# A change to a kernel

A Trainium2 kernel in raw Bass. Each change is traced through the code before it is run; then its result is given, and at the end why.

## The inputs

From the reference program:

~~~python
kernel_name = 'mk_seq_postln_d2_jaxref_r8_2ad373'
~~~

The reference program's inputs, by name, type and shape:

~~~text
L0_attn_x: float32 [1, 1024, 256]
L0_attn_Wq: float32 [16, 256, 16]
L0_attn_bq: float32 [16, 16]
L0_attn_Wk: float32 [16, 256, 16]
L0_attn_bk: float32 [16, 16]
L0_attn_Wv: float32 [16, 256, 16]
L0_attn_bv: float32 [16, 16]
L0_attn_Wo: float32 [256, 256]
L0_attn_bo: float32 [256]
L0_ffn_w_router: float32 [8, 256]
L0_ffn_wg: float32 [8, 128, 256]
L0_ffn_wu: float32 [8, 128, 256]
L0_ffn_wd: float32 [8, 256, 128]
L0_ffn_sw_gate: float32 [512, 256]
L0_ffn_sw_up: float32 [512, 256]
L0_ffn_sw_down: float32 [256, 512]
L0_ffn_gate_w: float32 [1, 256]
L1_attn_wq: float32 [256, 256]
L1_attn_wk: float32 [256, 256]
L1_attn_wv: float32 [256, 256]
L1_attn_wo: float32 [256, 256]
L1_ffn_Wg: float32 [256, 4]
L1_ffn_bg: float32 [4]
L1_ffn_W1: float32 [4, 256, 1024]
L1_ffn_W2: float32 [4, 1024, 256]
~~~

## The kernel

This version passes the check below. Parts that the changes do not touch are left out, as marked.

~~~python
from contextlib import ExitStack
import numpy as np
import concourse.bass as bass
from concourse import mybir
F32 = mybir.dt.float32
F32R = mybir.dt.float32r
BF16 = mybir.dt.bfloat16
U32 = mybir.dt.uint32
ALU = mybir.AluOpType
ACT = mybir.ActivationFunctionType
AX = mybir.AxisListType
P = 128
T = 1024
D = 256
H = 16
HD = D // H
NT = T // P
KD = D // P
HALF = 512
# ... lines 20 to 30 left out
C_ID, C_CM, C_CMT, C_T8, C_T4, C_IOTA, C_SLOT, C_TRI, C_TOK, C_REV, C_END = 0, 128, 256, 384, 448, 464, 720, 722, 850, 858, 866
ROWS = 3 * HD
SIDE = P // 2
# ... lines 34 to 41 stand in the diff
class Semaphores(ExitStack):
    def __init__(self, nc):
        super().__init__()
        self.nc, self.numbers = nc, []
    def __call__(self, name):
        sem = self.enter_context(self.nc.semaphore(name))
# ... lines 48 to 63 left out
def load_and_split(nc, mem, dram):
    with ExitStack() as ctx:
        sem = lambda name: mem["semaphore"](name)
        x_raw = ctx.enter_context(nc.sbuf_tensor("x_raw", [P, KD, T], F32))
        w_raw = ctx.enter_context(nc.sbuf_tensor("w_raw", [P, 4, KD * D], F32))
        consts_in, x_in, w_in = sem("consts_in"), [sem("x0_in"), sem("x1_in")], [sem("w0_in"), sem("w1_in")]
# ... lines 70 to 73 left out
        def _(sp):
            for k in range(KD):
                sp.dma_start(x_raw[:, k, :], dram["x_t"][:, k, :]).then_inc(x_in[k], 16)
# ... lines 77 to 79 left out
            sp.dma_start(mem["bias_qk"][:, :], dram["bias_qk"]).then_inc(rest_in, 16)
# ... lines 81 to 85 left out
        def _(act):
            for k in range(KD):
                act.wait_ge(x_in[k], 16)
                act.activation(mem["xt_h"][:, k, :], x_raw[:, k, :], ACT.Copy).then_inc(x_high, 1)
            for n in range(2):
                w = slice(2 * n, 2 * n + 2)
                act.wait_ge(w_in[n], 16)
                act.activation(mem["wa_h"][:, w, :], w_raw[:, w, :], ACT.Copy).then_inc(w_high, 1)
# ... lines 94 to 100 left out
        def _(dve):
            dve.memset(mem["v_ones"][:, :, :, HD:2 * HD], 1.0).then_inc(preset, 1)
# ... lines 103 to 105 left out
            for k in range(KD):
                dve.wait_ge(x_high, k + 1)
                dve.tensor_tensor(mem["xt_l"][:, k, :], x_raw[:, k, :], mem["xt_h"][:, k, :].bitcast(F32),
                                  ALU.subtract).then_inc(low_done, 1)
            for n in range(2):
                w = slice(2 * n, 2 * n + 2)
                dve.wait_ge(w_high, n + 1)
                dve.tensor_tensor(mem["wa_l"][:, w, :], w_raw[:, w, :], mem["wa_h"][:, w, :].bitcast(F32),
                                  ALU.subtract).then_inc(low_done, 1)
            dve.wait_ge(consts_in, 16)
            dve.tensor_copy(mem["wide_mask"][:, T - P:T], mem["consts"][:, C_CM:C_CMT]).then_inc(low_done, 1)
def attention(nc, mem, dram, layer):
    causal, rope = layer == 0, layer == 1
    ps = mem["ps"]
    units = [(t, m, n) for m in range(KD) for t in "qk" for n in range(2)]
# ... lines 121 to 144 left out
    with ExitStack() as ctx:
        sem = lambda name: mem["semaphore"](f"{name}_{layer}")
        sb = lambda name, shape, dt=F32: ctx.enter_context(nc.sbuf_tensor(f"{name}_{layer}", shape, dt))
        probs = sb("probs", [P, 4, T])
        part_rows = sb("part_rows", [P, 8, T], F32R)
# ... lines 150 to 157 stand in the diff
        max_rows, first_exp = sb("max_rows", [P, 2, 32]), sb("first_exp", [P, 1])
        sums, turned_sums, own = (sb(name, [P, 2, T // QUADS]) for name in ("sums", "turned_sums", "own"))
        own_parts = sb("own_parts", [P, 2, 2, T // QUADS], F32R)
        shared_sums = sb("shared_sums", [P, H // KD * T // P])
        unit_ready, unit_out, high_ready = sem("unit_ready"), sem("unit_out"), sem("high_ready")
        low_ready = [sem("low_ready0"), sem("low_ready1")]
        rope_step = sem("rope_step")
        late_ready, late_out, late_step, late_turned = sem("late_ready"), sem("late_out"), sem("late_step"), sem("late_turned")
        v_ready, v_out = sem("v_ready"), sem("v_out")
# ... lines 167 to 172 left out
        sums_written, row_written = (mem["pool_done"][n][layer] for n in ("sums_written", "row_written"))
        stored = [mem["pool_done"][n][layer] for n in ("y_stored0", "y_stored1")]
        group_in, group_done = [sem("group0_in"), sem("group1_in")], sem("group_done")
        group_out, inverse_in = [sem("group0_out"), sem("group1_out")], [sem("inverse0_in"), sem("inverse1_in")]
# ... lines 177 to 183 stand in the diff
        block = ctx.enter_context(nc.Block())
        def bank(b, a=0, n=HALF):
            return ps[:, b * HALF + a:b * HALF + a + n]
# ... lines 187 to 192 left out
        def part(u, low):
            t, m, n = units[u]
            return 4 * m + (2 * low if t == "q" else 3 - 2 * low)
# ... lines 196 to 198 left out
        def store_heads(queue, h, transfers, signal, count):
            rows = slice(h % 8 * HD, (h % 8 + 1) * HD)
            queue.wait_ge(signal, count)
            for c in transfers:
                dst = part_rows[rows, 2:4, :].bitcast(F32).rearrange("p l (i c x) -> p c l i x", c=QUADS, x=STRIP)[:, c, :, :, :]
# ... lines 204 to 210 stand in the diff
            return 5 + (half + 1) * (3 + causal)
        def by_strips(a):
# ... lines 213 to 216 left out
        def _(sp):
            def load_stacks(h):
                rows, g = slice(h % 8 * HD, (h % 8 + 1) * HD), h // 8 * 2
                four = part_rows[rows, 2 * g:2 * g + 4, :].bitcast(F32)
                crossed, plain = slice(0, 2 * HD), slice(2 * HD, ROWS)
                for into, src in ((crossed, four.rearrange("d (r c) t -> d r (c t)", c=2)), (plain, four[:, 0:4:3, :])):
                    sp.dma_start(stacks(h, into).bitcast(F32), src).then_inc(loaded[h % 4], 16)
            def load_max(h):
                sp.wait_ge(max_ready, h + 1)
# ... lines 226 to 238 stand in the diff
            def group_flat(g):
                heads = slice(GROUPS[g][0], GROUPS[g][1])
                return dram["sum_rows"][heads].rearrange("h t -> (h t)").rearrange("(p x) -> p x", x=64)
            def read_group(g):
                sp.wait_ge(row_written, 16 * GROUPS[g][1])
# ... lines 244 to 247 left out
            def spread_group(g):
                sp.wait_ge(group_out[g], 16)
                for h in range(*GROUPS[g]):
                    rows = slice(h % 8 * HD, (h % 8 + 1) * HD)
                    sp.dma_start(inverse[rows, g, :], dram["sum_rows"][h:h + 1].broadcast_to([HD, T])).then_inc(inverse_in[g], 16)
            for h in range(H):
                if h + 4 < H:
                    sp.wait_ge(st_ready, st_number((h + 1) * NT))
# ... lines 256 to 263 stand in the diff
                    write_group(0)
                if h == 12:
# ... lines 266 to 269 left out
            store_heads(sp, H - 2, range(QUADS), own_step, 5)
# ... lines 271 to 279 left out
        def _(pe):
            def unit(u):
                t, m, n = units[u]
                if u >= 4:
                    pe.wait_ge(unit_out, u - 3)
                cols = slice(n * HALF, (n + 1) * HALF)
                for r, name in enumerate([t, t + "p"][:1 + rope]):
                    for k in range(KD):
                        w = slice(k * D + m * P, k * D + (m + 1) * P)
                        mm = product(pe, bank(2 * (u % 4) + r),
                                     (mem["wa_h"][:, w_at[name], w], mem["wa_l"][:, w_at[name], w]),
                                     (mem["xt_h"][:, k, cols], mem["xt_l"][:, k, cols]), k == 0, k == KD - 1)
                mm.then_inc(unit_ready, 1)
            def late_products(u, r, k):
# ... lines 294 to 312 stand in the diff
                    toks, w = slice(t * P, (t + 1) * P), slice(k * D, (k + 1) * D)
                    mm = product(pe, bank(t % 2, 0, D), (mem["xt_h"][:, k, toks], mem["xt_l"][:, k, toks]),
# ... lines 315 to 331 left out
            def idle_scores(s, n):
                h, qt = s // NT, query_tile(s)
                if n < len(pieces(0, keys_end(qt))):
# ... lines 335 to 337 left out
                    pe.wait_ge(scores_free, min(last_in_banks(s), H * NT))
# ... lines 339 to 342 left out
            def transposed_scores(t, n):
                h, kt, at = t // NT, t % NT, st_number(t) + n
                if n >= len(st_pieces(t)):
                    return
                a, b = st_pieces(t)[n]
                if kt == 0 and n == 0:
# ... lines 349 to 356 stand in the diff
                h, kt = t // NT, t % NT
# ... lines 358 to 365 stand in the diff
                for c in range(QUADS):
                    out = bank(7, h % 2 * (T // QUADS) + first * STRIP, (NT - first) * STRIP)
                    cols = probs[:, t % 4, :].rearrange("p (i c x) -> p c i x", c=QUADS, x=STRIP)[:, c, first:, :]
                    mm = pe.matmul(out[c * 2 * HD:(c + 1) * 2 * HD, :], v_ones[:, h, kt, :], cols,
                                   start=kt == 0, stop=True, skip_group_check=True)
                if kt == NT - 1:
# ... lines 372 to 388 stand in the diff
            for t in range(H * NT):
                for n in range(2):
                    transposed_scores(t, n)
                    if t + LEAD < H * NT:
                        scores(t + LEAD, n)
                    elif causal and t + LEAD <= LAST_IDLE:
# ... lines 395 to 397 left out
            for t in range(H * NT, H * NT + NT):
# ... lines 399 to 413 left out
            for half in range(2):
                tiles = range(4 * half, 4 * half + 4)
                for t in tiles if rope else range(NT * half, NT):
# ... lines 417 to 423 left out
                for t in tiles:
                    project_last(t)
# ... lines 426 to 440 stand in the diff
                    v_to_sbuf(s + EARLY_V[layer])
# ... lines 442 to 450 stand in the diff
                               ).then_inc(high_ready, 1)
            if rope:
                late_to_sbuf(4)
                late_to_sbuf(5)
                late_high(4)
                late_to_sbuf(6)
# ... lines 457 to 462 stand in the diff
                    act.wait_ge(st_ready, at + 1)
                    act.activation(probs[:, t % 4, a:b], bank(at % 3, 0, b - a), ACT.Exp).then_inc(exp_done, 1)
            def take_sums(h):
                act.wait_ge(pv_ready, h + 1)
                if h >= 2:
                    act.wait_ge(sums_written, 16 * (h - 1))
# ... lines 469 to 476 stand in the diff
                    late_high(7)
                if t % NT == 1 and t > NT:
                    take_sums(t // NT - 1)
            if causal:
                act.wait_ge(x_in, 16)
                act.wait_ge(banks_free, 1)
                for n in range(4):
                    act.activation(bank(3 + n), mem["x"][:, 2 * n:2 * n + 2, :].rearrange("p t d -> p (t d)"), ACT.Copy).then_inc(seeded, 1)
# ... lines 485 to 494 stand in the diff
            def write_row(h):
                pool.wait_ge(sums_out, h + 1)
                pool.dma_start(dram["sum_rows"][h].rearrange("(c x) -> c x", c=QUADS), sums[HD:P:2 * HD, h % 2, :]
                               ).then_inc(row_written, 16)
            def load_sums(h):
                pool.wait_ge(sums_written, 16 * (h + 1))
                src = dram["head_sums"][h].rearrange("(c n d) x -> n d c x", c=QUADS, d=HD)
                dst = y_raw[h % 8 * HD:(h % 8 + 1) * HD, h // 8, :].rearrange("p (c x) -> p c x", c=QUADS)
                pool.dma_start(dst, src[0]).then_inc(stored[h // 8], 16)
            def split_max(h):
                high, low = mem["max_parts"][:, 0:NT], mem["max_parts"][:, NT:2 * NT]
# ... lines 506 to 508 left out
                pool.tensor_copy(high, row_max[:, h % 2, :]).then_inc(max_high, 1)
                pool.wait_ge(max_high, h + 1)
# ... lines 511 to 527 stand in the diff
                split_max(0)
                turn_late(5)
                late_low(4)
                turn_late(6)
                split_max(1)
                late_low(5)
                turn_late(7)
# ... lines 535 to 543 stand in the diff
                    split_max(h + 1)
                if causal:
                    pool.wait_ge(exp_done, st_number(t) + 1)
                    block_of = probs[:, t % 4, kt * P:(kt + 1) * P]
                    pool.affine_select(block_of, block_of, [[1, P]], ALU.is_ge, 0.0, base=0, channel_multiplier=-1).then_inc(masked, 1)
                if h and kt == 2 and h < H - 1:
# ... lines 550 to 556 stand in the diff
            def unit_to_flat(u):
                t, m, n = units[u]
                dve.wait_ge(unit_ready, u + 1)
                if u >= 2:
                    dve.wait_ge(low_ready[(u - 2) // 4], (u - 2) % 4 + 1)
                src, dst = bank(2 * (u % 4)), flat[:, u % 2, :]
                scale = HD ** -0.5 if t == "q" else 1.0
                if not rope:
                    bias = mem["bias_qk"][:, 2 * (t == "k") + m:2 * (t == "k") + m + 1]
# ... lines 566 to 573 stand in the diff
                                             in1=tables[:, 1, cols], op0=ALU.mult, op1=ALU.mult
                                             ).then_inc(rope_step, 1)
                    dve.wait_ge(rope_step, 2 * u + 2)
                    dve.tensor_tensor(dst, dst, turned[:, u % 2, :], ALU.add).then_inc(unit_out, 1)
            def tile_max(s):
# ... lines 579 to 581 left out
                if causal:
# ... lines 583 to 592 left out
                dve.transpose(max_rows[:, h % 2, :], mem["max_parts"][:, :].bitcast(F32)).then_inc(max_ready, 1)
            def unit_low(u):
# ... lines 595 to 606 stand in the diff
                dve.reciprocal(shared_sums[rows, :], shared_sums[rows, :]).then_inc(group_done, 1)
            for h in range(H):
# ... lines 609 to 616 left out
            turn_max(H - 1)
            def group(g, rows):
                dve.wait_ge(stored[g], 16 * (rows.stop // HD))
                dve.wait_ge(inverse_in[g], 16 * (rows.stop // HD))
# ... lines 621 to 624 left out
            def split(high, low, src, bias, high_done, count, low_done):
                if rope:
                    dve.tensor_copy(high, src).then_inc(high_done, 1)
                    dve.wait_ge(high_done, count)
                    dve.tensor_tensor(low, src, high.bitcast(F32), ALU.subtract).then_inc(low_done, 1)
                else:
                    dve.tensor_scalar(high, src, bias, None, ALU.add).then_inc(high_done, 1)
# ... lines 632 to 634 left out
            def own_head(h, src, count, cols):
                n = h % 2
                dve.stream_shuffle(turned_sums[:, n, cols], src[:, cols], [HD + i % HD for i in range(2 * HD)]).then_inc(own_step, 1)
                dve.wait_ge(own_step, count + 1)
                dve.reciprocal(turned_sums[:, n, cols], turned_sums[:, n, cols]).then_inc(own_step, 1)
                dve.wait_ge(own_step, count + 2)
                dve.tensor_tensor(own[:, n, cols], src[:, cols], turned_sums[:, n, cols], ALU.mult).then_inc(own_step, 1)
                if h == H - 1:
                    if not rope:
                        dve.wait_ge(own_step, count + 3)
                        dve.tensor_scalar(own[:, n, cols], own[:, n, cols], mem["bias_v"][:, KD + n:KD + n + 1], None, ALU.add).then_inc(own_step, 1)
# ... lines 646 to 653 left out
            dve.wait_ge(sums_out, H - 1)
            own_head(H - 2, sums[:, (H - 2) % 2, :], 0, slice(0, T // QUADS))
            group(1, slice(0, P - 2 * HD))
            dve.wait_ge(pv_ready, H)
# ... lines 658 to 675 left out
class NormStage:
    def __init__(self, nc, ctx, mem, name, first_bank=4, last=False, source=None, invert_after=4):
        self.mem, self.last, self.count, self.first_bank = mem, last, 0, first_bank
        self.invert_after = invert_after
        self.source = source or (lambda t: mem["x"][:, t, :])
        sb = lambda n, shape: ctx.enter_context(nc.sbuf_tensor(f"{n}_{name}", shape, F32))
        sem = lambda n: mem["semaphore"](f"{n}_{name}")
# ... lines 683 to 687 left out
        self.turned, self.high, self.low = sem("x_turned"), sem("xt_high"), sem("xt_low")
# ... lines 689 to 692 left out
    def bank(self, n):
        return self.mem["ps"][:, (self.first_bank + n) * HALF:(self.first_bank + n + 1) * HALF]
# ... lines 695 to 698 left out
    def invert(self, dve, g):
# ... lines 700 to 704 left out
        dve.scalar_tensor_tensor(out=self.shift[:, shifted], in0=self.mv[:, shifted, 0], scalar=-1.0, in1=self.rstd[:, shifted],
                                 op0=ALU.mult, op1=ALU.mult).then_inc(self.shift_ready, 1)
        if g:
            for t in range(6, NT):
                dve.tensor_scalar(self.mem["x"][:, t, :], self.source(t), self.mv[:, t, 0:1], self.rstd[:, t:t + 1],
                                  ALU.subtract, ALU.mult).then_inc(self.normed[2], 1)
    def scalar(self, act):
        x = self.mem["x"]
        for g in range(2):
            tiles = slice(4 * g, 4 * g + 4)
            act.wait_ge(self.step, 8 * (g + 1))
            act.activation(self.std[:, tiles], self.mv[:, tiles, 1], ACT.Sqrt, bias=self.mem["eps"][:, :]).then_inc(self.std_ready, 1)
# ... lines 717 to 720 left out
        if not self.last:
            for n in range(4):
                k, g = n % 2, n // 2
                act.wait_ge(self.turned, n + 1)
                act.activation(self.mem["xt_h"][:, k, g * HALF:(g + 1) * HALF], self.bank(n), ACT.Copy).then_inc(self.high, 1)
# ... lines 726 to 728 left out
    def tensor(self, pe, first):
# ... lines 730 to 741 left out
        for n in range(2, 4):
            pe.wait_ge(self.high, n + 1)
            self.keep_warm(pe, 3)
    def vector(self, dve):
        self.invert(dve, 1)
        if not self.last:
            for n in range(4):
                k, g = n % 2, n // 2
                dve.wait_ge(self.high, n + 1)
                xh = self.mem["xt_h"][:, k, g * HALF:(g + 1) * HALF]
                dve.tensor_tensor(self.mem["xt_l"][:, k, g * HALF:(g + 1) * HALF], self.bank(n), xh.bitcast(F32),
                                  ALU.subtract).then_inc(self.low, 1)
class Router:
    def __init__(self, nc, ctx, mem, name, columns, turned_bank, out, by_expert=None):
        self.mem, self.e, self.out = mem, columns, out
        sb = lambda n, shape, dt=F32: ctx.enter_context(nc.sbuf_tensor(f"{n}_{name}", shape, dt))
        sem = lambda n: mem["semaphore"](f"{n}_{name}")
# ... lines 759 to 761 left out
        self.high_ready, self.low_ready = sem("r_high"), sem("r_low")
        self.product_ready, self.product_out, self.logits_ready = sem("r_product"), sem("r_product_out"), sem("logits_ready")
    def scalar(self, act, raw):
        act.activation(self.parts[:, :, 0, :], raw.rearrange("p (k e) -> p k e", k=KD), ACT.Copy).then_inc(self.high_ready, 1)
    def products(self, pe):
        pe.wait_ge(self.low_ready, 1)
        for n in range(2):
            cols = slice(n * HALF, (n + 1) * HALF)
# ... lines 770 to 782 left out
    def vector(self, dve, raw):
        dve.wait_ge(self.high_ready, 1)
        dve.tensor_tensor(self.parts[:, :, 1, :], raw.rearrange("p (k e) -> p k e", k=KD), self.parts[:, :, 0, :].bitcast(F32),
                          ALU.subtract).then_inc(self.low_ready, 1)
# ... lines 787 to 791 left out
class TopTwo:
    def __init__(self, nc, ctx, mem, name, experts, tri):
        self.mem, self.e, self.tri = mem, experts, tri
        sb = lambda n, shape: ctx.enter_context(nc.sbuf_tensor(f"{n}_{name}", shape, F32))
        sem = lambda n: mem["semaphore"](f"{n}_{name}")
# ... lines 797 to 806 left out
    def vector(self, dve):
        e, step = self.e, self.step
        flat = lambda a: a[:, :, :].rearrange("p t (e j) -> p t e j", j=e)
# ... lines 810 to 814 left out
        dve.tensor_tensor(flat(self.above), other, mine, ALU.is_gt).then_inc(step, 1)
        dve.tensor_tensor(flat(self.equal), other, mine, ALU.is_equal).then_inc(step, 1)
        dve.wait_ge(step, 1)
        dve.tensor_tensor(self.shifted[:, :, :], self.logits[:, :, :], wide(self.top), ALU.subtract).then_inc(self.shift_ready, 1)
        dve.wait_ge(step, 3)
        dve.tensor_tensor(self.equal[:, :, :], self.equal[:, :, :], tri, ALU.mult).then_inc(step, 1)
# ... lines 821 to 823 left out
        dve.tensor_reduce(self.chosen[:, :, :], flat(self.above), AX.X, ALU.add).then_inc(step, 1)
        dve.wait_ge(step, 6)
        dve.wait_ge(self.exp_ready, 1)
        dve.scalar_tensor_tensor(out=self.expd[:, :, :], in0=self.chosen[:, :, :], scalar=2.0, in1=self.expd[:, :, :],
                                 op0=ALU.is_lt, op1=ALU.mult).then_inc(step, 1)
# ... lines 829 to 833 left out
        dve.tensor_tensor(self.weights[:, :, :], self.expd[:, :, :], wide(self.inv), ALU.mult).then_inc(self.done, 1)
def mixture_0(nc, mem, dram):
    ps, x, xt = mem["ps"], mem["x"], (mem["xt_h"], mem["xt_l"])
    with ExitStack() as ctx:
        sem = lambda name: mem["semaphore"](f"{name}_m0")
        sb = lambda name, shape, dt=F32: ctx.enter_context(nc.sbuf_tensor(f"{name}_m0", shape, dt))
# ... lines 840 to 854 left out
        router = Router(nc, ctx, mem, "m0", NR0, 4, ps[:, 6 * HALF:6 * HALF + 2 * NT * NR0])
        top = TopTwo(nc, ctx, mem, "m0", E0, C_T8)
        norm = NormStage(nc, ctx, mem, "m0")
        block = ctx.enter_context(nc.Block())
        G, U = 0, 2
        def bank(b):
            return ps[:, b * HALF:(b + 1) * HALF]
        def down_bank(t):
            return ps[:, (4 + t // 2) * HALF + (t % 2) * D:(4 + t // 2) * HALF + (t % 2 + 1) * D]
# ... lines 864 to 869 stand in the diff
                    sp.dma_start(raw[:, b, :], dram["w_chunks0"][bass.ds(i * 2 + (b + 2), 1), :, :]
                                 .rearrange("c p n -> (c p) n")).then_inc(loaded[b], 16)
        @block.gpsimd
        def _(pool):
            def low(c, b, w, high, done):
                pool.wait_ge(high, c + 1)
                pool.tensor_tensor(w_l[:, b, w], raw[:, b, w], w_h[:, b, w].bitcast(F32), ALU.subtract).then_inc(done, 1)
            low(0, 0, UPW, up_high, up_low)
            with pool.Fori(0, CH // 2 - 1) as i:
                for b in range(2):
                    low(i * 2 + (b + 1), 1 - b, UPW, up_high, up_low)
# ... lines 881 to 888 left out
        def _(pe):
            def up(c, b):
                pe.wait_ge(up_low, c + 1)
                for n in range(2):
                    pe.wait_ge(hidden_ready, c * 2 + (n + 1))
                    cols = slice(n * HALF, (n + 1) * HALF)
# ... lines 895 to 935 left out
        def _(act):
            def split_up(c, b, loads):
                act.wait_ge(loaded[b], 16 * loads)
                act.activation(w_h[:, b, UPW], raw[:, b, UPW], ACT.Copy).then_inc(up_high, 1)
            def split_down(c, b):
                act.activation(w_h[:, b, DNW], raw[:, b, DNW], ACT.Copy).then_inc(dn_high, 1)
            def silu(c, b):
                for n in range(2):
# ... lines 944 to 947 left out
                    act.activation(h_h[:, b, n * HALF:(n + 1) * HALF], hidden[:, n, :], ACT.Copy).then_inc(hh_ready, 1)
# ... lines 949 to 956 left out
            act.activation(gate[:, :], gate[:, :], ACT.Exp, scale=-1.0).then_inc(gate_exp, 1)
# ... lines 958 to 977 left out
            act.activation(mem["wa_h"][:, 4:10, :], w_next[:, :, :], ACT.Copy).then_inc(next_high, 1)
            norm.scalar(act)
        @block.vector
        def _(dve):
            def multiply(c, b):
                for n in range(2):
                    dve.wait_ge(silu_ready, c * 2 + (n + 1))
                    dve.tensor_tensor(hidden[:, n, :], gated[:, n, :], bank(U + n), ALU.mult).then_inc(hidden_ready, 1)
                    dve.wait_ge(hh_ready, c * 2 + (n + 1))
                    cols = slice(n * HALF, (n + 1) * HALF)
                    dve.tensor_tensor(h_l[:, b, cols], hidden[:, n, :], h_h[:, b, cols].bitcast(F32), ALU.subtract
                                      ).then_inc(hl_ready, 1)
            def add_up(c, b):
                for t in range(NT):
                    dve.wait_ge(down_ready, c * NT + (t // 2 * 2 + 2))
                    dve.wait_ge(added, c * NT + (t + 1))
                    dve.scalar_tensor_tensor(out=x[:, t, :], in0=down_bank(t), scalar=share[:, t, bass.ds(c, 1)],
                                             in1=x[:, t, :], op0=ALU.mult, op1=ALU.add).then_inc(added, 1)
            def add_shared():
                for t in range(NT):
                    dve.wait_ge(down_ready, (CH - 1) * NT + (t // 2 * 2 + 2))
                    dve.wait_ge(added, E0 * NT + (t + 1))
                    dve.scalar_tensor_tensor(out=x[:, t, :], in0=down_bank(t), scalar=share[:, t, E0:E0 + 1],
                                             in1=x[:, t, :], op0=ALU.mult, op1=ALU.add).then_inc(added, 1)
# ... lines 1002 to 1034 left out
def mixture_1(nc, mem, dram):
# ... lines 1036 to 1039 left out
    with ExitStack() as ctx:
        sem = lambda name: mem["semaphore"](f"{name}_m1")
        sb = lambda name, shape, dt=F32: ctx.enter_context(nc.sbuf_tensor(f"{name}_m1", shape, dt))
# ... lines 1043 to 1051 left out
        before_memory = sb("before", [P, NT * (NT + 1) // 2, P], BF16)
# ... lines 1053 to 1083 left out
        def bank(b, a=0, n=HALF):
            return ps[:, b * HALF + a:b * HALF + a + n]
        LOGITS, HOT, DOWN, ROW, XG, SMALL, UP = 0, 0, 1, 2, 4, 5, 6
        NQ = MT1 // 2
        W_AT = lambda e, n: 2 * n + e % 2
# ... lines 1089 to 1093 left out
        def before(a):
            at = a * NT - a * (a - 1) // 2
# ... lines 1096 to 1121 left out
        def _(pool):
# ... lines 1123 to 1125 left out
            def weights_low(e, q):
                cols = slice(q * HALF, (q + 1) * HALF)
# ... lines 1128 to 1165 left out
        def _(act):
# ... lines 1167 to 1169 left out
            def split_piece(e, q):
                cols = slice(q * HALF, (q + 1) * HALF)
# ... lines 1172 to 1182 left out
            for n in range(2):
                act.activation(x_h[:, 4 * n:4 * n + 4, :], x[:, 4 * n:4 * n + 4, :], ACT.Copy).then_inc(xh_ready, 1)
            act.activation(ident[:, :], consts[:, C_ID:C_ID + P], ACT.Copy).then_inc(preset, 1)
# ... lines 1186 to 1188 left out
            for n in range(2):
                act.wait_ge(turned_ready, n + 1)
                act.activation(part_row[:, n * HALF:(n + 1) * HALF], bank(XG + n)[0:2 * E1, :], ACT.Copy).then_inc(part_row_out, 1)
            split_slots(0)
            for e in range(E1):
                for q in range(NQ):
# ... lines 1195 to 1200 left out
                    act.activation(g_h[:, q * HALF:(q + 1) * HALF], bank(up_bank(n)), ACT.Copy).then_inc(gh_ready, 1)
                    if e < LAST:
                        split_piece(e + 1, q)
                    if e == LAST:
                        act.wait_ge(hot_turned, q + 1)
                        act.activation(one_hot_t[:, 0, q // 2, q % 2 * HALF:(q % 2 + 1) * HALF], bank(HOT), ACT.Copy).then_inc(hot_t_out, 1)
# ... lines 1207 to 1215 left out
            act.activation(y_parts[0][:, 0, :, :], scaled[:, LAST, :, :], ACT.Copy).then_inc(yh_ready, 1)
# ... lines 1217 to 1346 left out
        def _(dve):
            def weights_low(e):
                at = W_AT(e, 0)
                dve.wait_ge(w_high[0], e + 1)
                dve.tensor_tensor(w_l[:, at, :], raw[:, 0, :], w_h[:, at, :].bitcast(F32), ALU.subtract).then_inc(w_low[0], 1)
# ... lines 1352 to 1368 left out
            dve.tensor_tensor(p_l, top.weights[:, :, :], p_h.bitcast(F32), ALU.subtract).then_inc(parts_ready, 1)
            for n in range(2):
                tiles = slice(4 * n, 4 * n + 4)
                dve.wait_ge(xh_ready, n + 1)
                dve.tensor_tensor(x_l[:, tiles, :], x[:, tiles, :], x_h[:, tiles, :].bitcast(F32), ALU.subtract).then_inc(xl_ready, 1)
# ... lines 1374 to 1386 left out
            def assign(e):
                dve.wait_ge(before_ready, NT * (e + 1))
                dve.tensor_tensor(base[:, :], consts[:, C_REV:C_REV + NT], behind[:, :], ALU.subtract).then_inc(base_ready, 1)
# ... lines 1390 to 1400 left out
            def split_slots(e):
                dve.wait_ge(xgh_ready, e + 1)
                dve.tensor_tensor(xg_l[:, :, :], bank(XG).rearrange("p (k s) -> p k s", k=KD), xg_h[:, :, :].bitcast(F32),
                                  ALU.subtract).then_inc(xgl_ready, 1)
            def scale(e, b):
                dve.wait_ge(down_ready, e + 1)
                dve.wait_ge(p_ready, e + 1)
                dve.tensor_tensor(scaled[:, b, :, :], bank(DOWN).rearrange("p (s d) -> p s d", s=ST),
                                  p_slot[:, e % 2, :].unsqueeze(2).broadcast_to([P, ST, D]), ALU.mult).then_inc(scaled_ready, 1)
            def split_result(e, b, at):
                dve.wait_ge(yh_ready, at + 1)
# ... lines 1412 to 1419 left out
            for e in range(E1):
                if e == 0:
                    assign(1)
                for q in range(NQ):
                    n = NQ * e + q
                    dve.wait_ge(gh_ready, n + 1)
                    cols = slice(q * HALF, (q + 1) * HALF)
# ... lines 1427 to 1443 left out
def program(nc, dram):
    dram = dict(dram)
# ... lines 1446 to 1448 left out
    dram["head_sums"] = nc.dram_tensor("head_sums", (H, P, T // QUADS), F32, kind="Internal").ap()
    with ExitStack() as ctx:
        def sb(c, name, shape, dt=F32):
            return c.enter_context(nc.sbuf_tensor(name, shape, dt))
        mem = {
            "ps": ctx.enter_context(nc.psum_tensor("ps", [P, 8 * HALF], F32)),
            "x": sb(ctx, "x", [P, NT, D]),
            "xt_h": sb(ctx, "xt_h", [P, KD, T], F32R),
            "xt_l": sb(ctx, "xt_l", [P, KD, T], F32R),
            "y_sums": sb(ctx, "y_sums", [P, 3, KD, T]),
            "consts": sb(ctx, "consts", [P, C_END]),
# ... lines 1460 to 1465 stand in the diff
            mem |= {
# ... lines 1467 to 1472 stand in the diff
                "stacks": sb(heads, "stacks", [P, 2, 2, T], F32R),
                "v_ones": sb(heads, "v_ones", [P, H, NT, 2 * HD]),
                "row_max": sb(heads, "row_max", [P, 2, NT]),
                "max_parts": sb(heads, "max_parts", [P, 32], F32R),
            }
            mem["q_stack"], mem["k_stack"] = mem["stacks"][:, :, 0, :], mem["stacks"][:, :, 1, :]
            with Semaphores(nc) as mem["semaphore"]:
# ... lines 1480 to 1482 left out
                mem["semaphore"].clear()
            last = ctx.enter_context(Semaphores(nc))
            mem["semaphore"] = last
# ... lines 1486 to 1496 left out
    for at, e in ((C_T8, E0), (C_T4, E1)):
# ... lines 1498 to 1549 left out
    dram = {k: nc.dram_tensor(f"in_{k}", v.shape, F32, kind="ExternalInput").ap() for k, v in arrays.items()}
# ... lines 1551 to 1554 left out
~~~

## The check

Each version is built for the chip and then run in the instruction-level simulator with its race detector on. The run must end, and the outputs must be finite and agree with the reference within bounds. A version can fail by a data race, a semaphore race, a deadlock, NaN or inf, wrong values, a read of memory that it has not written, or a refusal by the build. The simulator fills memory that was never written with NaN and refuses most reads of bytes that still belong to an earlier tile.

## Change 1, to the kernel above

~~~diff
--- before.py
+++ after.py
@@ -34,8 +34,9 @@
 TOP = SIDE - 2
 QUADS = P // (2 * HD)
 STRIP = P // QUADS
-EARLY_V = (5, 8)
+EARLY_V = (8, 8)
 LEAD = 16
+LATE_AFTER = (1, 3, 9, 11)
 LAST_IDLE = H * NT + LEAD - 3
 V_AFTER = ((2, 3, 5, 5, 7, 8, 9, 9), (2, 3, 4, 5, 6, 7, 8, 9))
 GROUPS = ((0, H // 2), (H // 2, H - 2))
@@ -150,8 +151,9 @@
         halves = lambda n: probs[:, n, :].rearrange("p (u c) -> p u c", u=2)
         flat, turned = halves(0), halves(1)
         masked_scores = mem["y_sums"][:, 1, :, :]
-        tables = sb("tables", [P, 2, T]) if rope else None
-        late_raw = mem["y_sums"][:, 1:3, :, :].rearrange("p n k t -> p (n k t)").rearrange("p (u r c) -> p u r c", u=4, r=2)
+        tables = mem["tables"]
+        late_raw = mem["y_sums"][:, 2 - rope:3, :, :].rearrange("p n k t -> p (n k t)").rearrange("p (u r c) -> p u r c", u=4, r=1 + rope)
+        late_bias = sb("late_bias", [P, 1])
         yt_h, yt_l = part_rows[:, 0:4:2, :], part_rows[:, 1:4:2, :]
         y_raw, normed, inverse = (mem["y_sums"][:, n, :, :] for n in range(3))
         v_ones, row_max = mem["v_ones"], mem["row_max"]
@@ -177,7 +179,7 @@
         group_normed, group_high, group_low = sem("group_normed"), sem("group_high"), sem("group_low")
         own_step, own_stored = sem("own_step"), sem("own_stored")
         x_in, banks_free, seeded = sem("x_tokens_in"), sem("banks_free"), sem("seeded")
-        tables_in = [sem("tables0_in"), sem("tables1_in")]
+        bias_scaled = sem("bias_scaled")
         o_ready = sem("o_ready")
         norm = NormStage(nc, ctx, mem, f"a{layer}", first_bank=3, source=lambda t: out_bank(t), invert_after=3)
         mem["first_in"] = [sem("first0_in"), sem("first1_in"), sem("router_in")]
@@ -204,7 +206,9 @@
                 queue.dma_start(dst, own_parts[c * 2 * HD:c * 2 * HD + HD, h % 2, :, :].bitcast(F32)
                                 .rearrange("p l (i x) -> p l i x", x=STRIP)).then_inc(own_stored, 16)
         def late_bank(u, r):
-            return bank(((0, 1), (2, 7))[u % 2][r])
+            return bank(((0, 1), (2, 7))[u % 2][r] if rope else (0, 1, 2, 7)[u - 4])
+        def late_count(u, r):
+            return (u - 4) * (1 + rope) + r + 1
         def out_bank(t):
             return bank(3 + t // 2, t % 2 * D, D)
         def own_count(half):
@@ -226,13 +230,11 @@
                 for i in range(4):
                     dst = stack("q_stack", h, slice(TOP, SIDE)).bitcast(F32).rearrange("l (t i c) -> l t i c", i=4, c=32)[:, :, i, :]
                     sp.dma_start(dst, max_rows[32 * i:32 * i + 2 * NT, h % 2, :]).then_inc(max_loaded[h % 4], 16)
-            if rope:
-                for n in range(2):
-                    cols = slice(n * HALF, (n + 1) * HALF)
-                    sp.dma_start(tables[:, :, cols], dram["rope"][:, :, cols]).then_inc(tables_in[n], 16)
             sp.wait_ge(low_ready[0], 4)
             for h in range(4):
                 load_stacks(h)
+            if causal:
+                sp.dma_start(mem["x"][:, :, :], dram["x_tokens"]).then_inc(x_in, 16)
             load_max(0)
             load_max(1)
             sp.wait_ge(low_ready[1], 4)
@@ -256,8 +258,6 @@
                     load_stacks(h + 4)
                 if h + 2 < H:
                     load_max(h + 2)
-                if h == 2 and causal:
-                    sp.dma_start(mem["x"][:, :, :], dram["x_tokens"]).then_inc(x_in, 16)
                 if h == 9:
                     read_group(0)
                 if h == 11:
@@ -294,19 +294,19 @@
                 t, m, n = units[u]
                 name, cols, w = t + "p" if r else t, slice(n * HALF, (n + 1) * HALF), slice(k * D + m * P, k * D + (m + 1) * P)
                 if k == 0:
-                    if u == 4:
-                        pe.wait_ge(v_out, NT - 1 + r)
-                    elif u == 5:
+                    if u == 4 or u == 5 and causal:
+                        pe.wait_ge(v_out, NT - 1 + r + (u - 4))
+                    elif u == 5 or causal:
                         pe.wait_ge(unit_out, 4)
                     else:
-                        pe.wait_ge(late_out, 2 * (u - 6) + r + 1)
+                        pe.wait_ge(late_out, late_count(u - 2, r))
                 mm = product(pe, late_bank(u, r), (mem["wa_h"][:, w_at[name], w], mem["wa_l"][:, w_at[name], w]),
                              (mem["xt_h"][:, k, cols], mem["xt_l"][:, k, cols]), k == 0, k == KD - 1)
                 if k == KD - 1:
                     mm.then_inc(late_ready, 1)
             def project_v(t):
                 if t < 2:
-                    pe.wait_ge(unit_out, 1 if rope else 5)
+                    pe.wait_ge(unit_out, 1)
                 else:
                     pe.wait_ge(v_out, t - 1)
                 for k in range(KD):
@@ -349,8 +349,8 @@
                     pe.wait_ge(max_loaded[h % 4], 64 * (h // 4 + 1))
                 if at >= 3:
                     pe.wait_ge(exp_done, at - 2)
-                elif rope:
-                    pe.wait_ge(late_out, at + 5)
+                else:
+                    pe.wait_ge(late_out, at + 1 + 4 * rope)
                 pe.matmul(bank(at % 3, 0, b - a), stack("k_stack", h, slice(0, SIDE))[:, kt * P:(kt + 1) * P],
                           stack("q_stack", h, slice(0, SIDE))[:, a:b], start=True, stop=True).then_inc(st_ready, 1)
             def times_v(t):
@@ -358,8 +358,8 @@
                 first = kt if causal else 0
                 if kt == 0 and h:
                     pe.wait_ge(sums_out, h)
-                elif kt == 0 and rope:
-                    pe.wait_ge(late_out, 8)
+                elif kt == 0:
+                    pe.wait_ge(late_out, late_count(7, rope))
                 pe.wait_ge(exp_done, st_number(t + 1))
                 if causal:
                     pe.wait_ge(masked, t + 1)
@@ -372,17 +372,21 @@
                     mm.then_inc(pv_ready, 1)
             def keep_warm(b, n):
                 pe.matmul(bank(b, 0, n), mem["wa_h"][:, 0, 0:P], mem["xt_h"][:, 0, 0:n], start=True, stop=True)
-            for u in range(4 if rope else 8):
+            for u in range(4):
                 unit(u)
             for t in range(EARLY_V[layer]):
                 project_v(t)
             for s in range(LEAD):
                 if s < 2:
-                    pe.wait_ge(unit_out, s + (3 if rope else 7))
+                    pe.wait_ge(unit_out, s + 3)
                 scores(s, 0)
                 scores(s, 1)
-                if rope:
-                    late_products(4 + s // 4, s % 4 // 2, s % 2)
+                if rope and s % 2:
+                    for k in range(KD):
+                        late_products(4 + s // 4, s % 4 // 2, k)
+                elif causal and s in LATE_AFTER:
+                    for k in range(KD):
+                        late_products(4 + LATE_AFTER.index(s), 0, k)
                 if s + EARLY_V[layer] < NT:
                     project_v(s + EARLY_V[layer])
             pe.wait_ge(v_out, NT)
@@ -426,15 +430,19 @@
             norm.tensor(pe, 4)
         @block.scalar
         def _(act):
-            for u, (t, m, n) in enumerate(units[:4 if rope else 8]):
+            def unit_high(u):
                 act.wait_ge(unit_out, u + 1)
-                act.activation(part_rows[:, part(u, False), n * HALF:(n + 1) * HALF], flat[:, u % 2, :], ACT.Copy
+                act.activation(part_rows[:, part(u, False), u % 2 * HALF:(u % 2 + 1) * HALF], flat[:, u % 2, :], ACT.Copy
                                ).then_inc(high_ready, 1)
             def v_to_sbuf(tile):
                 act.wait_ge(v_ready, tile + 1)
                 act.activation(v_ones[:, :, tile, 0:HD], bank(tile % 2, 0, D).rearrange("p (h d) -> p h d", d=HD),
                                ACT.Copy).then_inc(v_out, 1)
+            for u in range(3):
+                unit_high(u)
             for tile in range(EARLY_V[layer]):
+                if tile == 3 * rope:
+                    unit_high(3)
                 v_to_sbuf(tile)
             for s in range(LEAD):
                 if s + EARLY_V[layer] < NT:
@@ -442,9 +450,15 @@
             act.activation(first_exp[:, :], mem["eps"][:, :], ACT.Exp)
             def late_to_sbuf(u):
                 for r in range(2):
-                    act.wait_ge(late_ready, 2 * (u - 4) + r + 1)
+                    act.wait_ge(late_ready, late_count(u, r))
                     act.activation(late_raw[:, u - 4, r, :], late_bank(u, r), ACT.Copy, scale=HD ** -0.5 if units[u][0] == "q" else 1.0
                                    ).then_inc(late_out, 1)
+            def late_with_bias(u):
+                bias, scale = (late_bias[:, :], HD ** -0.5) if units[u][0] == "q" else (mem["bias_qk"][:, 3:4], 1.0)
+                act.wait_ge(late_ready, late_count(u, 0))
+                act.activation(late_raw[:, u - 4, 0, :], late_bank(u, 0), ACT.Identity, bias=bias, scale=scale).then_inc(late_turned, 1)
+                act.activation(part_rows[:, part(u, False), u % 2 * HALF:(u % 2 + 1) * HALF], late_bank(u, 0), ACT.Identity,
+                               bias=bias, scale=scale).then_inc(late_out, 1)
             def late_high(u):
                 act.wait_ge(late_turned, u - 3)
                 act.activation(part_rows[:, part(u, False), u % 2 * HALF:(u % 2 + 1) * HALF], late_raw[:, u - 4, 0, :], ACT.Copy
@@ -457,6 +471,10 @@
                 late_high(5)
                 late_to_sbuf(7)
                 late_high(6)
+            else:
+                act.wait_ge(bias_scaled, 1)
+                for u in range(4, 8):
+                    late_with_bias(u)
             def exps(t):
                 for n, (a, b) in enumerate(st_pieces(t)):
                     at = st_number(t) + n
@@ -469,8 +487,6 @@
                     act.wait_ge(row_written, 16 * (h - 1))
                 act.activation(sums[:, h % 2, :], bank(7, h % 2 * (T // QUADS), T // QUADS), ACT.Copy).then_inc(sums_out, 1)
             act.wait_ge(low_ready[0], 4)
-            if causal:
-                act.wait_ge(low_ready[1], 4)
             for t in range(H * NT):
                 exps(t)
                 if rope and t == NT - 1:
@@ -485,10 +501,6 @@
             norm.scalar(act)
         @block.gpsimd
         def _(pool):
-            def unit_low(u):
-                high, low = [part_rows[:, part(u, l), u % 2 * HALF:(u % 2 + 1) * HALF] for l in (False, True)]
-                pool.wait_ge(high_ready, u + 1)
-                pool.tensor_tensor(low, flat[:, u % 2, :], high.bitcast(F32), ALU.subtract).then_inc(low_ready[u // 4], 1)
             def write_sums(h):
                 pool.wait_ge(sums_out, h + 1)
                 pool.dma_start(dram["head_sums"][h], sums[:, h % 2, :]).then_inc(sums_written, 16)
@@ -511,17 +523,21 @@
                 pool.tensor_tensor(low, row_max[:, h % 2, :], high.bitcast(F32), ALU.subtract).then_inc(max_low, 1)
             def turn_late(u):
                 cols, (a, b) = slice(u % 2 * HALF, (u % 2 + 1) * HALF), (late_raw[:, u - 4, r, :] for r in range(2))
-                if u < 6:
-                    pool.wait_ge(tables_in[u % 2], 16)
-                pool.wait_ge(late_out, 2 * (u - 4) + 1)
+                if u == 4:
+                    pool.wait_ge(mem["tables_in"], 16)
+                pool.wait_ge(late_out, late_count(u, 0))
                 pool.tensor_tensor(a, a, tables[:, 0, cols], ALU.mult).then_inc(late_step, 1)
-                pool.wait_ge(late_out, 2 * (u - 4) + 2)
+                pool.wait_ge(late_out, late_count(u, 1))
                 pool.tensor_tensor(b, b, tables[:, 1, cols], ALU.mult).then_inc(late_step, 1)
                 pool.wait_ge(late_step, 2 * (u - 4) + 2)
                 pool.tensor_tensor(a, a, b, ALU.add).then_inc(late_turned, 1)
             def late_low(u):
                 high, low = [part_rows[:, part(u, l), u % 2 * HALF:(u % 2 + 1) * HALF] for l in (False, True)]
-                pool.wait_ge(high_ready, u + 1)
+                if rope:
+                    pool.wait_ge(high_ready, u + 1)
+                else:
+                    pool.wait_ge(late_turned, u - 3)
+                    pool.wait_ge(late_out, u - 3)
                 pool.tensor_tensor(low, late_raw[:, u - 4, 0, :], high.bitcast(F32), ALU.subtract).then_inc(low_ready[1], 1)
             if rope:
                 turn_late(4)
@@ -535,9 +551,11 @@
                 late_low(6)
                 late_low(7)
             else:
-                for u in range(4, 8):
-                    unit_low(u)
+                late_low(4)
+                late_low(5)
                 split_max(0)
+                late_low(6)
+                late_low(7)
             for t in range(H * NT):
                 h, kt = t // NT, t % NT
                 if kt == 0 and h >= rope and h + 1 < H:
@@ -550,7 +568,7 @@
                     write_row(h - 1)
                 if h and kt == 4 and h < H - 1:
                     write_sums(h - 1)
-                if h >= 2 and kt == 1:
+                if h >= 2 and kt == (1 if h == H - 1 else 6):
                     load_sums(h - 2)
         @block.vector
         def _(dve):
@@ -566,8 +584,8 @@
                     dve.tensor_scalar(dst, src, bias, scale, ALU.add, ALU.mult).then_inc(unit_out, 1)
                 else:
                     cols = slice(n * HALF, (n + 1) * HALF)
-                    if u < 2:
-                        dve.wait_ge(tables_in[n], 16)
+                    if u == 0:
+                        dve.wait_ge(mem["tables_in"], 16)
                     dve.scalar_tensor_tensor(out=dst, in0=src, scalar=scale, in1=tables[:, 0, cols],
                                              op0=ALU.mult, op1=ALU.mult).then_inc(rope_step, 1)
                     dve.scalar_tensor_tensor(out=turned[:, u % 2, :], in0=bank(2 * (u % 4) + 1), scalar=scale,
@@ -595,12 +613,13 @@
                 high, low = [part_rows[:, part(u, l), u % 2 * HALF:(u % 2 + 1) * HALF] for l in (False, True)]
                 dve.wait_ge(high_ready, u + 1)
                 dve.tensor_tensor(low, flat[:, u % 2, :], high.bitcast(F32), ALU.subtract).then_inc(low_ready[0], 1)
-            for u in range(4 if rope else 8):
+            if causal:
+                dve.tensor_scalar(late_bias[:, :], mem["bias_qk"][:, 1:2], HD ** -0.5, None, ALU.mult).then_inc(bias_scaled, 1)
+            for u in range(4):
                 unit_to_flat(u)
-                if 1 <= u <= 4:
+                if u:
                     unit_low(u - 1)
-            if rope:
-                unit_low(3)
+            unit_low(3)
             def invert_group(g):
                 rows = slice(0, T * (GROUPS[g][1] - GROUPS[g][0]) // 64)
                 dve.wait_ge(group_in[g], 16)
@@ -864,6 +883,7 @@
         @block.sync
         def _(sp):
             sp.dma_start(w_next[:, :, :], dram["w_attn"][:, 4:10, :]).then_inc(next_in, 16)
+            sp.dma_start(mem["tables"][:, :, :], dram["rope"]).then_inc(mem["tables_in"], 16)
             with sp.Fori(0, CH // 2 - 1) as i:
                 for b in range(2):
                     sp.wait_ge(dn_low, i * 2 + (b + 1))
@@ -1460,6 +1480,7 @@
             "eps": sb(ctx, "eps", [P, 1]),
             "bias_g": sb(ctx, "bias_g", [P, E1]),
         }
+        mem["tables_in"] = ctx.enter_context(nc.semaphore("tables_in"))
         mem["pool_done"] = {n: [ctx.enter_context(nc.semaphore(f"{n}_{layer}")) for layer in range(2)]
                             for n in ("sums_written", "row_written", "y_stored0", "y_stored1")}
         with ExitStack() as heads:
@@ -1467,6 +1488,7 @@
                 "wide_mask": sb(heads, "wide_mask", [P, T]),
                 "bias_qk": sb(heads, "bias_qk", [P, 4]),
                 "bias_v": sb(heads, "bias_v", [P, KD + 2]),
+                "tables": sb(heads, "tables", [P, 2, T]),
                 "last_raw": sb(heads, "last_raw", [P, 2, D]),
                 "wa_h": sb(heads, "wa_h", [P, 10, KD * D], F32R),
                 "wa_l": sb(heads, "wa_l", [P, 10, KD * D], F32R),
~~~

### Trace

1. Hunks in order, no judgement.
   - Constants: `EARLY_V` becomes (8, 8); `LATE_AFTER` is new.
   - Attention buffers: `tables` comes from `mem`; `late_raw` is `y_sums[:, 2:3]` in layer 0 and `1:3` in layer 1; `late_bias` [P,1] is new.
   - Semaphores: `bias_scaled` replaces the two local `tables_in`.
   - `late_bank`/`late_count`: layer 0 late banks are 0, 1, 2, 7.
   - SP: table loads removed; the `x_tokens` load moves before `load_max(0)`.
   - PE: four early units, then late products; waits of `project_v`, `transposed_scores` and `times_v` change.
   - ACT: `unit_high` is interleaved with V; `late_with_bias` is new; the `low_ready[1]` wait is dropped.
   - Pool: `late_low` replaces `unit_low`; `load_sums` moves from kt 1 to kt 6.
   - DVE: computes `late_bias`, then four units.
   - `mixture_0` loads `tables`; `program` allocates `tables` and `tables_in`.

2. Early units. Units 0..3 are q/k of m=0, units 4..7 of m=1. In layer 0, `unit(u)` uses banks 0, 2, 4, 6. DVE order is flat0, flat1, low0, flat2 (`low_ready[0]` 1), low1, flat3 (`low_ready[0]` 2), low2, low3. ACT runs `unit_high` 0, 1, 2, then unit 3 before V tile 0 (layer 0) or tile 3 (layer 1). No ACT wait needs a later ACT instruction: PE issues all units unconditionally, and `project_v(2)` needs only `v_out` 1. No cycle. The column rewrite from `n` to `u % 2` is equal, since n alternates.

3. V banks. `project_v(0)` and `(1)` wait for `unit_out` 1. Bank 0 held unit 0, whose DVE read increments `unit_out`. Bank 1 is unused in layer 0 and is unit 0's second product in layer 1, read before the final `unit_out` through `rope_step`. Later tiles wait for `v_out` t-1. Closed.

4. Late products, layer 0. `LATE_AFTER` puts units 4..7 after s = 1, 3, 9, 11. u=4 on bank 0 waits for `v_out` 7 (tile 6 was the last there); u=5 on bank 1 waits for `v_out` 8; u=6 on bank 2 and u=7 on bank 7 wait for `unit_out` 4, which covers unit 1 on bank 2. ACT reaches all eight V copies without a late wait. In layer 1 odd s issues both k: s=1 is (4,0), s=3 is (4,1), s=15 is (7,1); `late_count(u-2,r)` equals the old `2*(u-6)+r+1`. Closed.

5. ACT late path. `late_ready` increments once per unit in layer 0 and the wait is `u-3`. Is the arithmetic the same? The old form was (x+b)*scale; the new one is scale*x + b*scale, with `late_bias` = column 1 (q, m=1) times HD**-0.5. Column 3 with scale 1 serves k. The Trainium skill's ScalarE page gives func(scale*in+bias), with [P,1] pointer biases allowed and identity listed among cheap functions. `bias_scaled` orders the DVE write before ACT's read. Legal.

6. Bank release. The first activation has only `late_turned`; the second increments `late_out`. Could PE overwrite bank 0 while the first still reads? The PSUM page calls ScalarE's queue strict FIFO, and both reads are on ScalarE in program order, so the second one's completion follows the first. `transposed_scores` waits for `late_out` at+1, giving 1, 2, 3 for banks 0, 1, 2. `times_v` waits for `late_count(7, rope)`: 4 in layer 0, 8 in layer 1, which frees bank 7.

7. Pool `late_low` in layer 0 waits for both `late_turned` and `late_out` at u-3, so the raw and high writes are both covered. Deadlock? Pool does lows 4 and 5 (s = 1, 3), `split_max(0)` (head 0 scores, s up to 7), then lows 6 and 7 (s = 9, 11), then `split_max(1)` at t=0. SP blocks in `load_max(1)` before `low_ready[1]`, but what that needs of pool is `split_max(1)`, after its lows. No cycle from the printed lines; the bodies of `scores` and the DVE head loop are left out.

8. Dropped ACT wait. `exps(0)` writes `probs[:, 0, :]`, which is `flat`. Only units 0..3 now use `flat`, and `low_ready[0]` 4 covers their last reads. The late reads are on `y_sums[2]`, disjoint from `masked_scores` on `y_sums[1]`. `inverse` also lies on `y_sums[2]`, but SP writes it after its own wait for `low_ready[1]` 4. Closed.

9. `x_tokens`. `mem["x"]` is persistent, and the printed readers wait for `x_in` 16. No printed earlier user of `x` exists. Closed on those lines.

10. `load_sums(h-2)` at kt 6. It waits for `sums_written` 16*(h-1), but `write_sums(h-1)` has already gone out at kt 4. For h=5: writes 0..4 are issued and the wait is 64. Formerly the kt 1 wait stood before write 4. Could write 4's increments satisfy the wait for write 3? `take_sums(4)` waited only for 48, so nothing printed proves write 3 finished before write 4 starts. The DMA page warns that two DMAs in flight on one semaphore can do this on the chip.

11. What does that mean for the check? `row_written` has the same shape in the starting version: `write_row(h-1)` follows `take_sums(h-1)`, which waited for rows up to h-3, while `take_sums(h)` waits for 16*(h-1) with row h-1 possibly out. Both sets are DMAs from the one Pool queue, and that version passed, which suggests the detector orders increments of one queue. This does not prove safety on the chip, so the suspicion stays open as a risk. At h=15 the kt 1 wait is 16*14, with exactly writes 0..13 issued in this loop, so no extra.

12. `tables`. `mixture_0` SP fills it and increments `tables_in` by 16. The semaphore belongs to the outer `ctx`, as the `pool_done` semaphores do, outside the cleared set. DVE waits at u=0 and Pool at `turn_late(4)`, each once for the whole DMA, before first reads. Layer 0 never reads `tables`. It is allocated in `heads` beside `wa_h`, which `mixture_0` also writes for layer 1.

13. Space. Layer 1 already held 8 KiB of tables; layer 0 has the same other printed tensors, so it fits likewise. `mixture_0` gains 8 KiB and its list is left out, so the total cannot be formed; that is a residual build risk.

14. Weighing. The riskiest change is the moved `load_sums` wait, a possible semaphore race; next is space in `mixture_0`. The riskiest new access is PE overwriting banks 0..2 after ACT's double read, closed by `pe.wait_ge(late_out, at + 1 + 4 * rope)`. No certain failure was found, so the forecast is a pass, with the semaphore race as the likeliest alternative.

Verdict before the run: it passes the check (chance of passing: 70 in 100).

### Result

The version failed with a semaphore race.

~~~text
SemaphoreRace: Pool (I-2690) waits for semaphore $101 sums_written_0 >= 16, which can be met by Pool (I-2659) (incremented it to 16) and also by Pool (I-2684) (incremented it to 32): on hardware the wait may pass after either.
~~~

## Trying a fix

Step 10 found it. The wait for 16 is `load_sums(0)` at h=2, kt 6; the increments to 16 and 32 are `write_sums(0)` and `write_sums(1)`, the latter issued at kt 4. The moved wait returns before kt 2; the load can stay at kt 6.

~~~diff
--- before.py
+++ after.py
@@ -510,5 +510,4 @@
                                ).then_inc(row_written, 16)
             def load_sums(h):
-                pool.wait_ge(sums_written, 16 * (h + 1))
                 src = dram["head_sums"][h].rearrange("(c n d) x -> n d c x", c=QUADS, d=HD)
                 dst = y_raw[h % 8 * HD:(h % 8 + 1) * HD, h // 8, :].rearrange("p (c x) -> p c x", c=QUADS)
@@ -569,4 +568,6 @@
                 if h and kt == 4 and h < H - 1:
                     write_sums(h - 1)
+                if h >= 2 and kt == 1:
+                    pool.wait_ge(sums_written, 16 * (h - 1))
                 if h >= 2 and kt == (1 if h == H - 1 else 6):
                     load_sums(h - 2)
~~~

At kt 1 of head h exactly writes 0 to h-2 are issued, so only they can meet 16*(h-1); `write_row(h-1)` and `write_sums(h-1)` then follow them, as in the starting version. The load at kt 6 still follows the wait, and head 15 waits for 16*14 just before its load. No semaphore total or buffer changes. The remaining risk is another fault hidden by this one, such as a left-out reader; it weighs little. Chance of passing: 86 in 100.

The patched version passed the check.

The pass confirms that a `sums_written` wait at kt 1 with the load left at kt 6 satisfies the check; it was not run on a chip. The patch cures the fault and gives up the later wait: Pool again stops at kt 1. For the reported wait alone, any point before `write_sums(h-1)` at kt 4 would do. The place before kt 2 matters for `write_row(h-1)`: no other printed line orders its increment after that of row h-2, and `take_sums(h)` waits for just rows 0 to h-2. That placement was not tested alone.

## Why change 1 failed

The message names a wait that either of two increments can meet. An increment that a wait did not count is safe when it is ordered after the wait, or after the increments that the wait counted. With the wait at kt 6, that of `write_sums(1)` is ordered after neither. The kernel's own kt 1 wait protected these lines, and probably the rows too, since a strongly ordered semaphore write follows that engine's earlier writes. A chip can be harmed: the DMA page says two in-flight DMAs sharing a semaphore may pass a wait early, so `head_sums[0]` could be read before it has fully landed.

The trace in hindsight. Step 10 found the cause, including the right arithmetic at h=5. Step 11 discounted it: "which suggests the detector orders increments of one queue". That inferred a checker rule from `row_written` passing, without asking what ordered the rows there.

The printed starting order supplies a candidate: the `load_sums` wait at kt 1 stood between successive writes of both kinds, and the change moved it behind the next write of each. So `row_written` was probably not the same shape. Tracing h=2, where `take_sums(1)` has no wait on `sums_written`, would have given the exact ambiguity.

Step 14 then ranked a fault present on the program's own order below a pass. The `mixture_0` space risk of step 13 did not materialise: the failing version reached the race detector, and the patched version passed.

To carry over. When a wait is moved later on its own queue past the next DMA that increments the same semaphore, recount at the first trip which increments can meet it. Each one that the wait does not count must be ordered after the wait or after the counted increments. List too what else the old position ordered, waits on other engines included: here the kt 1 wait also put `write_sums(h-1)` after write h-2, which the `sums_written` wait in `take_sums(h)` on ACT relies on.
